# On-chip transposes of the normalised rows and the softmax weights moved to float32r through aliased SBUF tensors, with an in-kernel comparison against the float32 transpose

A Trainium2 kernel in raw Bass, reviewed for correctness before it was run.

## The reference

~~~python
import numpy as np
import jax
import jax.numpy as jnp
def _softmax(x, axis=-1):
    return jax.nn.softmax(x, axis=axis)
def _gelu(x):
    return jax.nn.gelu(x, approximate=True)
def _silu(x):
    return jax.nn.silu(x)
def _sigmoid(x):
    return jax.nn.sigmoid(x)
def _layernorm(x, axis=-1, eps=1e-05):
    m = jnp.mean(x, axis=axis, keepdims=True)
    v = jnp.var(x, axis=axis, keepdims=True)
    return (x - m) / jnp.sqrt(v + eps)
def _scatter_add(tgt, idx, src, axis=0):
    return tgt.at[idx].add(src)
def _segment_sum(src, seg, n):
    return jax.ops.segment_sum(src, seg, n)
kernel_name = 'mk_adaln_d1_jaxref_r4_24379b'
def setup_inputs(seed: int=0):
    np.random.seed(seed)
    _w = jnp.asarray
    def _L0_attn_setup():
        import jax, jax.numpy as jnp
        import numpy as np
        H = 1024
        D = H // 4
        key = jax.random.key(seed)
        k1, k2, k3, k4, k5 = jax.random.split(key, 5)
        x = jax.random.normal(k1, (4, 1024, H), dtype=jnp.float32)
        s_in = 1.0 / np.sqrt(H)
        Wqkv = jax.random.normal(k2, (H, 3 * D), dtype=jnp.float32) * s_in
        bqkv = jax.random.normal(k3, (3 * D,), dtype=jnp.float32) * 0.01
        Wo = jax.random.normal(k4, (D, H), dtype=jnp.float32) * (1.0 / np.sqrt(D))
        bo = jax.random.normal(k5, (H,), dtype=jnp.float32) * 0.01
        return {'x': x, 'Wqkv': Wqkv, 'bqkv': bqkv, 'Wo': Wo, 'bo': bo}
    _L0_attn_in = _L0_attn_setup()
    def _L0_ffn_setup():
        import jax, jax.numpy as jnp
        import numpy as np
        LORA_RANK = 16
        LORA_ALPHA = 16
        LORA_SCALE = LORA_ALPHA / LORA_RANK
        key = jax.random.key(seed)
        k1, k2, k3, k4, k5 = jax.random.split(key, 5)
        B, S, D_IN, D_OUT, N_LORA, R = (8, 512, 1024, 1024, 3, LORA_RANK)
        std = 1.0 / np.sqrt(D_IN)
        x = jax.random.normal(k1, (B, S, D_IN), dtype=jnp.float32)
        weight = jax.random.truncated_normal(k2, -3.0, 3.0, (D_OUT, D_IN), dtype=jnp.float32) * std
        bias = jax.random.normal(k3, (D_OUT,), dtype=jnp.float32) * 0.01
        lora_A = jax.random.normal(k4, (N_LORA, R, D_IN), dtype=jnp.float32) * std
        lora_B = jax.random.normal(k5, (N_LORA, D_OUT, R), dtype=jnp.float32) * 0.02
        lora_start_indices = jnp.arange(4, dtype=jnp.int64) * 2
        return {'x': x, 'weight': weight, 'bias': bias, 'lora_A': lora_A, 'lora_B': lora_B, 'lora_start_indices': lora_start_indices}
    _L0_ffn_in = _L0_ffn_setup()
    _L0_c = _w((lambda *s: np.random.randn(*s).astype(np.float32) * 0.05)(4, 1024))
    _L0_wmod = _w((lambda *s: np.random.randn(*s).astype(np.float32) * 0.05)(1024, 6 * 1024) * 1024 ** (-0.5))
    _d = {'L0_attn_x': _L0_attn_in['x'], 'L0_attn_Wqkv': _L0_attn_in['Wqkv'], 'L0_attn_bqkv': _L0_attn_in['bqkv'], 'L0_attn_Wo': _L0_attn_in['Wo'], 'L0_attn_bo': _L0_attn_in['bo'], 'L0_ffn_weight': _L0_ffn_in['weight'], 'L0_ffn_bias': _L0_ffn_in['bias'], 'L0_ffn_lora_A': _L0_ffn_in['lora_A'], 'L0_ffn_lora_B': _L0_ffn_in['lora_B'], 'L0_ffn_lora_start_indices': _L0_ffn_in['lora_start_indices'], 'L0_c': _L0_c, 'L0_wmod': _L0_wmod}
    _x0 = _d['L0_attn_x']
    _d['L0_attn_x'] = jax.random.normal(jax.random.fold_in(jax.random.key(seed), 1), (4, 1024, 1024), dtype=_x0.dtype)
    del _x0
    return _d
def reference(L0_attn_x, L0_attn_Wqkv, L0_attn_bqkv, L0_attn_Wo, L0_attn_bo, L0_ffn_weight, L0_ffn_bias, L0_ffn_lora_A, L0_ffn_lora_B, L0_ffn_lora_start_indices, L0_c, L0_wmod):
    def _L0_attn_ref(x, Wqkv, bqkv, Wo, bo):
        import jax, jax.numpy as jnp
        import numpy as np
        H = 1024
        D = H // 4
        B, S, C = x.shape
        d = C // 4
        qkv = jnp.einsum('bsc,cf->bsf', x, Wqkv) + bqkv
        qkv = qkv.reshape(B, S, 3, d)
        q, k, v = (qkv[:, :, 0], qkv[:, :, 1], qkv[:, :, 2])
        scale = 1.0 / jnp.sqrt(jnp.float32(d)).astype(x.dtype)
        attn = jnp.einsum('bqd,bkd->bqk', q, k) * scale
        attn = jax.nn.softmax(attn, axis=-1)
        out = jnp.einsum('bqk,bkd->bqd', attn, v)
        return jnp.einsum('bqd,dc->bqc', out, Wo) + bo
    def _L0_ffn_ref(x, weight, bias, lora_A, lora_B, lora_start_indices):
        import jax, jax.numpy as jnp
        import numpy as np
        LORA_RANK = 16
        LORA_ALPHA = 16
        LORA_SCALE = LORA_ALPHA / LORA_RANK
        y = jnp.einsum('bsd,od->bso', x, weight) + bias
        B = x.shape[0]
        seg = jnp.searchsorted(lora_start_indices, jnp.arange(B), side='right') - 1
        adapter_idx = jnp.clip(seg - 1, 0, lora_A.shape[0] - 1)
        A = lora_A[adapter_idx]
        Bw = lora_B[adapter_idx]
        lo = jnp.einsum('bsr,bor->bso', jnp.einsum('bsd,brd->bsr', x, A), Bw) * LORA_SCALE
        use_lora = (seg > 0)[:, None, None]
        return y + jnp.where(use_lora, lo, jnp.zeros((), dtype=y.dtype))
    x = L0_attn_x
    mod = (_silu(L0_c) @ L0_wmod).reshape(L0_c.shape[0], 6, 1, -1)
    sa, ca, ga, sb, cb, gb = (mod[:, 0], mod[:, 1], mod[:, 2], mod[:, 3], mod[:, 4], mod[:, 5])
    ga = (2 * (ga >= 0) - 1) * jnp.maximum(jnp.abs(ga), 0.25)
    gb = (2 * (gb >= 0) - 1) * jnp.maximum(jnp.abs(gb), 0.25)
    h = _layernorm(x, axis=-1) * (1 + ca) + sa
    x = x + ga * _L0_attn_ref(h, L0_attn_Wqkv, L0_attn_bqkv, L0_attn_Wo, L0_attn_bo)
    h = _layernorm(x, axis=-1) * (1 + cb) + sb
    x = x + gb * _L0_ffn_ref(h, L0_ffn_weight, L0_ffn_bias, L0_ffn_lora_A, L0_ffn_lora_B, L0_ffn_lora_start_indices)
    return x
_drawn_inputs = setup_inputs
def setup_inputs(seed=0):
    import zlib
    import numpy as np
    out = dict(_drawn_inputs(seed))
    spreads = {}
    factors = {'L0_attn_Wqkv': 3.772,
     'L0_attn_bqkv': 8.0,
     'L0_attn_Wo': 3.732,
     'L0_attn_bo': 64.0,
     'L0_ffn_bias': 64.0,
     'L0_ffn_lora_A': 4.094,
     'L0_ffn_lora_B': 4.12}
    for name, (base, spread) in spreads.items():
        noise = np.random.default_rng([zlib.crc32(name.encode()), seed]).standard_normal(out[name].shape)
        drawn = base * np.exp(spread * noise) if base else spread * noise
        out[name] = jnp.asarray(drawn.astype(out[name].dtype))
    for name, factor in factors.items():
        out[name] = (out[name] * factor).astype(out[name].dtype)
    return out
~~~

## The kernel before

This version passed the check below.

Parts that the change does not touch are left out, as marked.

~~~python
from contextlib import ExitStack
import numpy as np
import concourse.bass as bass
from concourse import mybir
F32 = mybir.dt.float32
F32R = mybir.dt.float32r
I32 = mybir.dt.int32
ALU = mybir.AluOpType
ACT = mybir.ActivationFunctionType
AX_X = mybir.AxisListType.X
P = 128
B, S, H = 4, 1024, 1024
D = H // 4
CT = H // P
DT = D // P
BANK = 512
CHUNK = 512
QT = S // P
MODS = 6
CA, SA, GA, SB, CB, GB = range(MODS)
MOD_COLUMN = (1, 0, 2, 3, 4, 5)
PARTS = ((1, 0), (1, 1), (2, 0), (2, 1), (0, 0), (0, 1))
STATS = 5
ROWS = 4
GA_ROW, BO_ROW, GB_ROW, BIAS_ROW = range(ROWS)
NL, RANK = 3, 16
LO_ROW = 64
EPS = 1e-5
SCALE = float(D) ** -0.5
LAST = B - 1
# ... lines 31 to 47 left out
PE_ORDER = [
# ... lines 49 to 186 left out
ACT_ORDER = [
# ... lines 188 to 247 left out
DVE_ORDER = [
# ... lines 249 to 360 left out
SP_ORDER = [
# ... lines 362 to 401 left out
POOL_ORDER = [
# ... lines 403 to 419 left out
    ("YS", 1, 1, 1, 0), ("YS", 1, 1, 1, 1), ("R2", 2, 0, 1, 0), ("R2", 2, 0, 1, 1), ("RS2", 11), ("YS", 2, 0, 0, 0),
    ("R2", 2, 1, 0, 0), ("YS", 2, 0, 0, 1), ("YS", 2, 0, 1, 0), ("R2", 2, 1, 0, 1), ("RS2", 12), ("R2", 2, 1, 1, 0),
    ("YS", 2, 0, 1, 1), ("RS2", 13), ("R2", 2, 1, 1, 1), ("YS", 2, 1, 0, 0), ("RS2", 14), ("R2", 3, 0, 0, 0),
    ("YS", 2, 1, 0, 1), ("YS", 2, 1, 1, 0), ("R2", 3, 0, 0, 1), ("R2", 3, 0, 1, 0), ("YS", 2, 1, 1, 1),
    ("R2", 3, 0, 1, 1), ("YS", 3, 0, 0, 0), ("YS", 3, 0, 0, 1), ("R2", 3, 1, 0, 0), ("RS2", 15), ("R2", 3, 1, 0, 1),
    ("YS", 3, 0, 1, 0), ("R2", 3, 1, 1, 0), ("YS", 3, 0, 1, 1), ("YS", 3, 1, 0, 0), ("R2", 3, 1, 1, 1),
    ("YS", 3, 1, 0, 1), ("YS", 3, 1, 1, 0), ("YS", 3, 1, 1, 1),
]
def build_block(nc, x, x_cols, wqkv, wo, w2t_in, lora_a, lora_b, starts, wmod, small_in, consts_in, pick_in, y):
    with ExitStack() as ctx:
        def sb(name, shape, dt=F32, at=ctx):
            return at.enter_context(nc.sbuf_tensor(name, shape, dt))
        def sem(name):
            return ctx.enter_context(nc.semaphore(name))
        x1_dram = nc.dram_tensor("x1_dram", [B * S, H], F32, kind="Internal").ap()
        stats_dram = nc.dram_tensor("stats_dram", [2 * B, 8, P], F32, kind="Internal").ap()
        rows_dram = nc.dram_tensor("rows_dram", [ROWS * B * CT, P], F32, kind="Internal").ap()
        pair = {n: ctx.enter_context(nc.psum_tensor(f"pair{n}", [P, 2 * BANK], F32)) for n in "ABCD"}
        consts = sb("consts", [P, P + B + 1])
        ident, sel, which = consts[:, 0:P], consts[:, P:P + B], consts[:, P + B:P + B + 1]
        small = sb("small", [P, CT * B + 3 * DT + 2 * CT])
        cT = small[:, 0:CT * B]
        bqkvT = small[:, CT * B:CT * B + 3 * DT]
        boT = small[:, CT * B + 3 * DT:CT * B + 3 * DT + CT]
        biasT = small[:, CT * B + 3 * DT + CT:CT * B + 3 * DT + 2 * CT]
        modT = sb("modT", [P, MODS, B, CT])
        bias_qkv = sb("bias_qkv", [P, 3 * DT, B])
        bo_b = sb("bo_b", [P, CT, B])
        stat = sb("stat", [P, 2, 2, 4])
        lines = sb("lines", [3 * B * CT, P])
        rows_sb, stat_sb = lines[0:2 * B * CT, :], lines[2 * B * CT:2 * B * CT + QT, :]
        row_cols = sb("row_cols", [P, ROWS, B, CT])
        picked = sb("picked", [P, B])
        bn = sb("bn", [P, 2, 2, 6])
        mv = sb("mv", [P, 2, 2])
        rstd = sb("rstd", [P, 2, 2])
        power = sb("power", [P, 4])
        eps = sb("eps", [P, 4])
        var = sb("var", [P, 4])
        fence = sb("fence", [P, 1])
        neg_max = sb("neg_max", [P, QT])
        total = sb("total", [P, QT])
        r_total = sb("r_total", [P, QT])
        xs = sb("xs", [P, 2, H])
        bc = xs[:, 1, :]
        with ExitStack() as early:
            z_cols = [sb("z0_cols", [P, CT, CHUNK], at=early)]
        h_lo = [sb("h0_lo", [P, CT, CHUNK], F32R)]
        h_hi = [sb("h0_hi", [P, CT, CHUNK], F32R)]
        start_i = sb("start_i", [P, B], I32)
        scT = sb("scT", [P, CT * B + 28])
        sign = sb("sign", [P, B * CT])
        c_exp, size = sign, cT
        start_f = sb("start_f", [P, B])
        le = sb("le", [P, B, B])
        s1 = sb("s1", [P, B])
        s2 = sb("s2", [P, B])
        s3 = sb("s3", [P, B])
        with ExitStack() as early:
            z_cols.append(sb("z1_cols", [P, CT, CHUNK], at=early))
        h_lo.append(sb("h1_lo", [P, CT, CHUNK], F32R))
        h_hi.append(sb("h1_hi", [P, CT, CHUNK], F32R))
        pt_hi, pt_lo = h_hi[1], h_lo[1]
        with ExitStack() as first:
            w_hi = sb("w_hi", [P, CT, 3 * D], F32R, at=first)
            w_lo = sb("w_lo", [P, CT, 3 * D], F32R, at=first)
            with ExitStack() as early:
                wm = [sb(f"wm{i}", [P, H], at=early) for i in range(4)]
            wo_hi = sb("wo_hi", [P, DT, H], F32R, at=first)
            wo_lo = sb("wo_lo", [P, DT, H], F32R, at=first)
            probs = sb("probs", [P, 2, S], at=first)
            row_bc = sb("row_bc", [P, H], at=first)
            mod_rows = row_bc
            xr = sb("xr", [P, 2, H], at=first)
            with ExitStack() as early:
                w_raw = [sb(f"w_raw{i}", [P, CT, D], at=early) for i in (0, 2, 1)]
                w_raw = [w_raw[0], w_raw[2], w_raw[1]]
            q_hi = sb("q_hi", [P, DT, S], F32R, at=first)
            q_lo = sb("q_lo", [P, DT, S], F32R, at=first)
            k_lo = sb("k_lo", [P, DT, S], F32R, at=first)
            with ExitStack() as early:
                wm += [sb(f"wm{i}", [P, H], at=early) for i in (4, 5, 6, 7)]
            k_hi = sb("k_hi", [P, DT, S], F32R, at=first)
            v_hi = sb("v_hi", [P, QT, D], F32R, at=first)
            v_lo = sb("v_lo", [P, QT, D], F32R, at=first)
        wo_raw = [xr, probs, probs, probs]
        rows_at = [xs[:, 0, :], probs[:, 0, :], probs[:, 1, :], xr[:, 0, :], xr[:, 1, :]]
        w2t = sb("w2t", [P, 2, 2 * BANK])
        w_sum = sb("w_sum", [P, 2, 2 * BANK])
# ... lines 509 to 596 left out
        pt_lo_made = sem("pt_lo_made")
        pv_done = sem("pv_done")
        o_hi_made = sem("o_hi_made")
        o_lo_made = sem("o_lo_made")
        o_done = sem("o_done")
        residual_made = sem("residual_made")
        x1_made = sem("x1_made")
        picks_made = sem("picks_made")
        pick_done = sem("pick_done")
        picked_made = sem("picked_made")
        lora_done = sem("lora_done")
        w_sum_made = sem("w_sum_made")
        w2_hi_made = sem("w2_hi_made")
        w2_lo_made = sem("w2_lo_made")
        f_done = sem("f_done")
        residual2_made = sem("residual2_made")
        y_gated = sem("y_gated")
        y_made = sem("y_made")
        def round_of(n):
            return n // 4, n // 2 % 2, n % 2
        def stat_place(b, t):
            return (t % STATS, 1 + t // STATS) if b == 0 else (0, 2 + 8 * (b - 1) + t + 1)
        def wm_slot(n):
            return n if n < 8 else (n - 8) % 6 if n < 16 else n % 4
        def wm_turn(n):
            return sum(wm_slot(k) == wm_slot(n) for k in range(n + 1))
        def wm_before(n):
            return max((k for k in range(n) if wm_slot(k) == wm_slot(n)), default=-1)
        def f_no(b, j, h, p):
            return 8 * b + 4 * j + 2 * h + p
        def res_turn(b, j):
            return 2 * b + j
        def wait(eng, s, value):
            if value > 0:
                eng.wait_ge(s, value)
        def wait_emptied(eng, before):
            if before is None:
                return
# ... lines 635 to 667 left out
            else:
                eng.wait_ge(y_gated, f_no(*i) + 1)
        def h_tile(h, n, half):
            _, j, r = round_of(n)
            return h[j][:, 4 * half:4 * half + 4, 2 * r * P:2 * (r + 1) * P]
        block = ctx.enter_context(nc.Block())
        @block.sync
        def _(sp):
            def step(what, i):
                if what == "Lsm":
                    sp.dma_start(small[:, :], small_in).then_inc(ld_small, 16)
# ... lines 679 to 710 left out
                elif what == "LT":
                    b, j, k = i
                    if b > 0:
                        sp.wait_ge(k_done, 4 * b - 2 + 2 * j)
                        sp.wait_ge(q_done, 4 * b - 2 + 2 * j)
                        sp.wait_ge(v_done, 4 * b - 2 + 2 * j)
                        if j == 1:
                            sp.wait_ge(pv_done, 4 * b)
                    c2 = slice(2 * k, 2 * k + 2)
                    sp.dma_start(z_cols[j][:, c2, :], x_cols[b, j, :, c2, :]).then_inc(ld_cols[j][k], 16)
                elif what == "LX":
                    n = i[0]
# ... lines 723 to 728 left out
                    for k in range(2):
                        t = 4 * j + 2 * r + k
                        sp.wait_ge(st_x1[k], 16 * (4 * b + t // 2 + 1))
                        row = b * S + t * P
                        sp.dma_start(xs[:, k, :], x1_dram[row:row + P, :]).then_inc(ld_xs[k], 16)
                elif what == "RS_":
                    g = i[0]
# ... lines 736 to 770 left out
                elif what == "LPK":
                    sp.wait_ge(k_done, 4 * B)
                    sp.wait_ge(q_done, 4 * B)
                    sp.wait_ge(v_done, 4 * B)
                    sp.dma_start(pick[:, :, :], pick_in.rearrange("s p n -> p s n")).then_inc(ld_pick, 16)
                elif what in ("LG2", "LR2"):
# ... lines 777 to 788 left out
                elif what == "LW2":
                    b, n = i
                    if b == 0 and n < 2:
                        sp.wait_ge(k_done, 4 * B)
                        sp.wait_ge(q_done, 4 * B)
                        sp.wait_ge(v_done, 4 * B)
                    wait(sp, w_sum_made, 8 * b + n - 1)
                    sp.dma_start(w2t[:, n % 2, :], w2t_in[n]).then_inc(ld_w2t[n % 2], 16)
# ... lines 797 to 810 left out
        @block.gpsimd
        def _(pool):
            nc.gpsimd.memset(power[:, :], -0.5).then_inc(g_step, 1)
            nc.gpsimd.memset(eps[:, :], EPS).then_inc(g_step, 1)
            pool.dma_start(start_i[:, :], starts.partition_broadcast(P)).then_inc(ld_starts, 16)
            def step(what, i):
                if what == "RS":
                    b, j = i
                    pool.wait_ge(stat_made, QT * b + 4 * j + 4)
                    wait(pool, rstd_made, 2 * b + j)
                    nc.gpsimd.tensor_tensor(var[:, :], stat[:, j, 1, :], eps[:, :], ALU.add).then_inc(var_eps, 1)
                    pool.wait_ge(var_eps, 2 * b + j + 1)
                    nc.gpsimd.tensor_tensor(stat[:, j, 1, :], var[:, :], power[:, :], ALU.pow).then_inc(rstd_made, 1)
                elif what == "RS2":
                    n = i[0]
                    pool.wait_ge(mv_made, 2 * n + 2)
                    nc.gpsimd.tensor_tensor(rstd[:, 0, :], mv[:, :, 1], eps[:, 0:2], ALU.add).then_inc(var_eps, 1)
                    pool.wait_ge(var_eps, 2 * B + n + 1)
                    nc.gpsimd.tensor_tensor(rstd[:, 1, :], rstd[:, 0, :], power[:, 0:2], ALU.pow).then_inc(rstd_made, 1)
                elif what == "RA":
# ... lines 831 to 833 left out
                    xt = xr[:, t % 2, :]
                    nc.gpsimd.tensor_tensor(xt, xt, row_bc[:, :], ALU.add).then_inc(residual_made, 1)
                elif what == "X1S":
                    b, t = i
# ... lines 838 to 840 left out
                elif what == "R2":
# ... lines 842 to 846 left out
                    row = row2_bc[:, h * BANK:(h + 1) * BANK].unsqueeze(1).to_broadcast([P, 2, BANK])
                    nc.gpsimd.tensor_tensor(rt, rt, row, ALU.add).then_inc(residual2_made, 1)
                elif what == "YS":
                    b, j, h, p = i
# ... lines 851 to 862 left out
        def _(act):
            def step(what, i, ps):
# ... lines 865 to 890 left out
                elif what == "HH":
# ... lines 892 to 894 left out
                    for ct in range(2 * k, 2 * k + 2):
                        nc.scalar.activation(h_hi[j][:, ct, :], z_cols[j][:, ct, :], ACT.Copy,
                                             scale=modT[:, CA, b, ct:ct + 1]).then_inc(h0_hi_made, 1)
                elif what == "RC":
                    g = i[0]
# ... lines 900 to 904 left out
                elif what == "AF":
# ... lines 906 to 909 left out
                    for cc in range(4):
                        ct = 4 * half + cc
                        part = ps[:, cc * 2 * P:(cc + 1) * 2 * P]
                        nc.scalar.activation(part, part, ACT.Identity, bias=modT[:, SB, b, ct:ct + 1],
                                             scale=modT[:, CB, b, ct:ct + 1]).then_inc(h_affine, 1)
                    act.wait_ge(h_affine, 4 * (2 * n + half) + 4)
                    nc.scalar.activation(h_tile(h_hi, n, half), ps[:, :].rearrange("p (c n) -> p c n", c=4),
                                         ACT.Copy).then_inc(h_hi_made, 1)
                elif what in ("QH", "KH"):
                    b, j, m = i
                    done, made, dst, col = ((q_done, q_hi_made, q_hi, 0) if what == "QH"
                                            else (k_done, k_hi_made, k_hi, DT))
                    act.wait_ge(done, 4 * b + 2 * j + m + 1)
                    act.wait_ge(bias_made, 1)
                    nc.scalar.activation(dst[:, m, j * CHUNK:(j + 1) * CHUNK], ps[:, m * BANK:(m + 1) * BANK],
                                         ACT.Identity, bias=bias_qkv[:, col + m, b:b + 1]).then_inc(made, 1)
                elif what == "VH":
                    b, j, p = i
                    act.wait_ge(v_done, 4 * b + 2 * j + p + 1)
                    nc.scalar.activation(v_hi[:, 4 * j + 2 * p:4 * j + 2 * p + 2, :],
                                         ps[:, p * BANK:(p + 1) * BANK].rearrange("p (t n) -> p t n", t=2),
# ... lines 931 to 983 left out
        def _(dve):
            chain = [0]
            def link(ins):
                chain[0] += 1
                ins.then_inc(v_step, 1)
                dve.wait_ge(v_step, chain[0])
            def step(what, i, ps):
                if what == "SI":
# ... lines 992 to 994 left out
                    link(nc.vector.reciprocal(c_exp[:, :], c_exp[:, :]))
                    nc.vector.tensor_tensor(scT[:, 0:CT * B], cT, c_exp[:, :], ALU.mult).then_inc(c_ready, 1)
                elif what == "MM":
                    s = i[0]
# ... lines 999 to 1004 left out
                    if s in (CA, CB):
                        nc.vector.tensor_scalar(dst, src, 1.0, None, ALU.add).then_inc(mod_made, 1)
                    elif s in (SA, SB):
                        nc.vector.tensor_copy(dst, src).then_inc(mod_made, 1)
                    else:
# ... lines 1010 to 1017 left out
                        if s == GA:
                            nc.vector.scalar_tensor_tensor(out, sign[:, :], -1.0, size, ALU.add,
                                                           ALU.mult).then_inc(row_cols_made, 1)
                            nc.vector.memset(fence[:, :], 0.0).then_inc(mod_made, 1)
                        else:
                            link(nc.vector.scalar_tensor_tensor(out, sign[:, :], -1.0, size, ALU.add, ALU.mult))
                            nc.vector.tensor_tensor(row_cols[:, BIAS_ROW, :, :], row_cols[:, GB_ROW, :, :],
                                                    biasT.unsqueeze(1).to_broadcast([P, B, CT]),
                                                    ALU.mult).then_inc(row_cols_made, 1)
                            nc.vector.memset(fence[:, :], 0.0).then_inc(mod_made, 1)
                elif what == "BO":
# ... lines 1029 to 1032 left out
                    nc.vector.tensor_tensor(row_cols[:, BO_ROW, :, :], row_cols[:, GA_ROW, :, :],
                                            bo_b[:, :, :].rearrange("p c b -> p b c"), ALU.mult).then_inc(wo_row_made, 1)
                elif what == "BQ":
                    dve.wait_ge(bias_done, 1)
                    link(nc.vector.tensor_tensor(bias_qkv[:, :, :], ps[:, 0:3 * DT * B].rearrange("p (f b) -> p f b", b=B),
                                                 bqkvT.unsqueeze(2).to_broadcast([P, 3 * DT, B]), ALU.add))
                    nc.vector.tensor_scalar(bias_qkv[:, 0:DT, :], bias_qkv[:, 0:DT, :], SCALE, None,
                                            ALU.mult).then_inc(bias_made, 1)
                elif what == "WQL":
                    part, half = i
# ... lines 1043 to 1045 left out
                    if part == 0:
                        nc.vector.scalar_tensor_tensor(w_lo[:, c4, cols], w_raw[part][:, c4, :], SCALE,
                                                       w_hi[:, c4, cols].bitcast(F32), ALU.mult, ALU.subtract).then_inc(w_lo_made, 1)
                    else:
                        nc.vector.tensor_tensor(w_lo[:, c4, cols], w_raw[part][:, c4, :], w_hi[:, c4, cols].bitcast(F32),
                                                ALU.subtract).then_inc(w_lo_made, 1)
                elif what == "ST":
                    b, t = i
                    place, turn = stat_place(b, t)
                    dve.wait_ge(ld_rows[place], 16 * turn)
                    if b > 0:
                        dve.wait_ge(stat_turned, 2 * (b - 1) + t // 4 + 1)
# ... lines 1058 to 1062 left out
                elif what == "Z":
# ... lines 1064 to 1069 left out
                    dve.wait_ge(ld_bc, 16 * (q + 1))
                    nc.vector.tensor_tensor(z, z, mean, ALU.subtract).then_inc(z_centred, 1)
                    dve.wait_ge(z_centred, 4 * q + k + 1)
                    nc.vector.tensor_tensor(z, z, over, ALU.mult).then_inc(z_made, 1)
                elif what == "HL":
                    b, j, k = i
                    q = 2 * b + j
                    for ct in range(2 * k, 2 * k + 2):
                        dve.wait_ge(h0_hi_made, 8 * q + ct + 1)
                        nc.vector.scalar_tensor_tensor(h_lo[j][:, ct, :], z_cols[j][:, ct, :],
                                                       modT[:, CA, b, ct:ct + 1], h_hi[j][:, ct, :].bitcast(F32),
                                                       ALU.mult, ALU.subtract).then_inc(h0_lo_made, 1)
                elif what == "ST2":
                    n = i[0]
                    for k in range(2):
                        dve.wait_ge(ld_xs[k], 16 * (n + 1))
                        for half in range(2):
                            nc.vector.bn_stats(bn[:, k, half, :], xs[:, k, half * BANK:(half + 1) * BANK]).then_inc(bn_made, 1)
                    dve.wait_ge(bn_made, 4 * n + 4)
                    nc.vector.memset(fence[:, :], 0.0)
                    for k in range(2):
                        nc.vector.bn_aggr(mv[:, k, :], bn[:, k, :, :].rearrange("p h n -> p (h n)")).then_inc(mv_made, 1)
                elif what == "NM":
                    n = i[0]
                    dve.wait_ge(rstd_made, 2 * B + n + 1)
                    for k in range(2):
                        nc.vector.tensor_scalar(xs[:, k, :], xs[:, k, :], mv[:, k, 0:1], rstd[:, 1, k:k + 1],
                                                ALU.subtract, ALU.mult).then_inc(x_normed, 1)
                elif what == "HL2":
                    n, half = i
                    dve.wait_ge(h_hi_made, 2 * n + half + 1)
                    nc.vector.tensor_tensor(h_tile(h_lo, n, half), ps[:, :].rearrange("p (c n) -> p c n", c=4),
                                            h_tile(h_hi, n, half).bitcast(F32), ALU.subtract).then_inc(h_lo_made, 1)
                elif what in ("QL", "KL"):
                    b, j, m = i
                    hi_made, made, hi, lo, col = ((q_hi_made, q_lo_made, q_hi, q_lo, 0) if what == "QL"
                                                  else (k_hi_made, k_lo_made, k_hi, k_lo, DT))
                    where = (slice(None), m, slice(j * CHUNK, (j + 1) * CHUNK))
                    dve.wait_ge(hi_made, 4 * b + 2 * j + m + 1)
                    nc.vector.scalar_tensor_tensor(lo[where], ps[:, m * BANK:(m + 1) * BANK],
                                                   bias_qkv[:, col + m, b:b + 1], hi[where].bitcast(F32),
                                                   ALU.add, ALU.subtract).then_inc(made, 1)
                elif what == "VL":
                    b, j, p = i
                    dve.wait_ge(v_hi_made, 4 * b + 2 * j + p + 1)
                    where = (slice(None), slice(4 * j + 2 * p, 4 * j + 2 * p + 2), slice(None))
                    nc.vector.tensor_tensor(v_lo[where], ps[:, p * BANK:(p + 1) * BANK].rearrange("p (t n) -> p t n", t=2),
                                            v_hi[where].bitcast(F32), ALU.subtract).then_inc(v_lo_made, 1)
                elif what == "GT":
                    b, d = i
# ... lines 1120 to 1123 left out
                    raw = wo_raw[b][:, d, :]
                    nc.vector.tensor_tensor(raw, raw, row_bc[:, :], ALU.mult).then_inc(wo_gated, 1)
                elif what == "WL":
                    b, d = i
                    dve.wait_ge(wo_hi_made, DT * b + d + 1)
                    nc.vector.tensor_tensor(wo_lo[:, d, :], wo_raw[b][:, d, :], wo_hi[:, d, :].bitcast(F32),
                                            ALU.subtract).then_inc(wo_lo_made, 1)
                elif what == "MX":
                    b, t = i
                    dve.wait_ge(s_done, QT * b + t + 1)
                    nc.vector.tensor_reduce(neg_max[:, t:t + 1], ps[:, :], AX_X, ALU.max, negate=True).then_inc(max_made, 1)
                elif what == "PL":
                    b, t = i
# ... lines 1137 to 1140 left out
                    nc.vector.tensor_tensor(pt_lo[where], ps[:, :].rearrange("p (k q) -> p k q", q=P),
                                            pt_hi[where].bitcast(F32), ALU.subtract).then_inc(pt_lo_made, 1)
                elif what == "OL":
                    b, j, m = i
                    dve.wait_ge(o_hi_made, 4 * b + 2 * j + m + 1)
                    where = (slice(None), m, slice(j * CHUNK, (j + 1) * CHUNK))
                    nc.vector.tensor_tensor(q_lo[where], ps[:, m * BANK:(m + 1) * BANK],
                                            q_hi[where].bitcast(F32), ALU.subtract).then_inc(o_lo_made, 1)
                elif what == "X1":
                    b, t = i
# ... lines 1151 to 1154 left out
                    nc.vector.scalar_tensor_tensor(xt, ps[:, :], r_total[:, t:t + 1], xt, ALU.mult,
                                                   ALU.add).then_inc(x1_made, 1)
                elif what == "ZL":
                    dve.wait_ge(k_done, 4 * B)
                    dve.wait_ge(q_done, 4 * B)
                    dve.wait_ge(v_done, 4 * B)
                    nc.vector.memset(a_raw[:, :], 0.0).then_inc(zeroed, 1)
                    nc.vector.memset(b_raw[:, :], 0.0).then_inc(zeroed, 1)
                elif what == "TLL":
# ... lines 1164 to 1177 left out
                    nc.vector.tensor_tensor(a_stack[LO_ROW:, :], a_raw[LO_ROW:, :], a_stack[LO_ROW:, :].bitcast(F32),
                                            ALU.subtract).then_inc(lora_lo, 1)
                    dve.wait_ge(lora_hi, 2)
                    nc.vector.tensor_tensor(b_stack[LO_ROW:, :], b_raw[LO_ROW:, :], b_stack[LO_ROW:, :].bitcast(F32),
                                            ALU.subtract).then_inc(lora_lo, 1)
                elif what == "PK":
                    b = i[0]
# ... lines 1185 to 1187 left out
                    for side in range(2):
                        nc.vector.tensor_scalar(pick_b[:, side, :], pick[:, side, :], picked[:, b:b + 1], None,
                                                ALU.mult).then_inc(picks_made, 1)
                elif what == "WS":
                    b, n = i
# ... lines 1193 to 1195 left out
                    dve.wait_ge(ld_w2t[slot], 16 * (4 * b + n // 2 + 1))
                    nc.vector.tensor_tensor(w_sum[:, slot, :], w2t[:, slot, :], ps[:, :], ALU.add).then_inc(w_sum_made, 1)
                elif what == "WL2":
                    b, n = i
                    h, cp = n // 4, n % 4
                    where = (slice(None), slice(2 * cp, 2 * cp + 2), slice(None))
                    dve.wait_ge(w2_hi_made, 8 * b + n + 1)
                    nc.vector.tensor_tensor(w2_lo[h][where], w_sum[:, n % 2, :].rearrange("p (c n) -> p c n", c=2),
                                            w2_hi[h][where].bitcast(F32), ALU.subtract).then_inc(w2_lo_made, 1)
                elif what == "FG":
                    b, j, h, p = i
                    n = f_no(b, j, h, p)
                    dve.wait_ge(f_done, n + 1)
                    dve.wait_ge(ld_gate2, 16 * (b + 1))
                    wait(dve, y_made, n)
                    gate = gate_bc[:, h * BANK:(h + 1) * BANK].unsqueeze(1).to_broadcast([P, 2, BANK])
                    nc.vector.tensor_tensor(gated[:, :].rearrange("p (t n) -> p t n", t=2),
                                            ps[:, :].rearrange("p (t n) -> p t n", t=2), gate, ALU.mult).then_inc(y_gated, 1)
                elif what == "FA":
                    b, j, h, p = i
                    n = f_no(b, j, h, p)
                    slot = 2 * h + p
                    dve.wait_ge(y_gated, n + 1)
                    dve.wait_ge(residual2_made, n + 1)
                    nc.vector.tensor_tensor(res[:, slot, :], res[:, slot, :], gated[:, :], ALU.add).then_inc(y_made, 1)
            nc.vector.memset(scT[:, :], 0.0).then_inc(zeroed, 1)
            for what, i, p in DVE_ORDER:
                step(what, i, pair[p] if p else None)
        @block.tensor
        def _(pe):
            def product3(out, left, right, first, last):
                nc.tensor.matmul(out, left[0], right[0], start=first, stop=False)
                nc.tensor.matmul(out, left[0], right[1], start=False, stop=False)
                return nc.tensor.matmul(out, left[1], right[0], start=False, stop=last)
            def both(hi, lo, *where):
                return hi[(slice(None),) + where], lo[(slice(None),) + where]
            def step(what, i, ps, before):
                wait_emptied(pe, before)
                if what == "DC":
                    k = i[0]
                    if k == 0:
                        pe.wait_ge(c_ready, 1)
                    pe.wait_ge(ld_wm[wm_slot(k)], 16)
                    for ct in range(CT):
                        last = nc.tensor.matmul(ps[:, ct * B:(ct + 1) * B], wm[wm_slot(k)][:, ct * P:(ct + 1) * P],
                                                scT[:, k * B:(k + 1) * B], start=(k == 0 and ct == 0), stop=(k == CT - 1),
                                                skip_group_check=True)
                    last.then_inc(mod_used, 1)
                elif what == "M":
                    s, hf = i
                    for k in range(4 * hf, 4 * hf + 4):
                        n = CT * s + k
                        q = 32 * (k % 4)
# ... lines 1249 to 1261 left out
                elif what == "RT0":
# ... lines 1263 to 1265 left out
                    nc.tensor.transpose(ps[0:QT, 0:P], stat[:, j, :, :].rearrange("p k t -> p (k t)"),
                                        ident).then_inc(stat_turned, 1)
                elif what == "SAW":
                    pe.wait_ge(mod_made, 2)
# ... lines 1270 to 1276 left out
                elif what == "RT":
# ... lines 1278 to 1282 left out
                    elif g == 1:
                        pe.wait_ge(wo_row_made, 1)
                        cols = row_cols[:, BO_ROW, :, :].rearrange("p b c -> p (b c)")
                    else:
                        pe.wait_ge(row_cols_made, 2)
                        cols = row_cols[:, GB_ROW:BIAS_ROW + 1, :, :].rearrange("p k b c -> p (k b c)")
                    nc.tensor.transpose(ps[0:(1, 1, 2)[g] * B * CT, 0:P], cols, ident).then_inc(rows_turned, 1)
                elif what == "TWO":
                    pe.wait_ge(ld_wo, 16)
                    pe.wait_ge(bias_made, 1)
                    for ct in range(CT):
                        for d in range(DT):
                            last = nc.tensor.matmul(ps[:, ct * B:(ct + 1) * B], wo_raw[0][:, d, ct * P:(ct + 1) * P],
                                                    bias_qkv[:, 2 * DT + d, :], start=(d == 0), stop=(d == DT - 1))
                    last.then_inc(wo_turned, 1)
                elif what == "T":
                    n, half = i
                    pe.wait_ge(x_normed, 2 * n + 2)
                    for cc in range(4):
                        for k in range(2):
                            ct = 4 * half + cc
                            last = nc.tensor.transpose(ps[:, (2 * cc + k) * P:(2 * cc + k + 1) * P],
                                                       xs[:, k, ct * P:(ct + 1) * P], ident)
                    last.then_inc(h_turned, 1)
                elif what in ("Q", "K"):
                    b, j, m = i
                    if b == 0:
                        pe.wait_ge(w_lo_made, 6 if what == "Q" else 2)
                    at = (0 if what == "Q" else D) + m * P
                    for ct in range(CT):
                        if b + j + m == 0 and what == "K":
                            pe.wait_ge(h0_lo_made, ct + 1)
                        elif ct == 0:
                            pe.wait_ge(h0_lo_made, 16 * b + 8 * j + 8)
                        last = product3(ps[:, m * BANK:(m + 1) * BANK], both(w_hi, w_lo, ct, slice(at, at + P)),
                                        both(h_hi[j], h_lo[j], ct, slice(None)), ct == 0, ct == CT - 1)
                    last.then_inc(q_done if what == "Q" else k_done, 1)
                elif what == "V":
                    b, j, p = i
                    pe.wait_ge(h0_lo_made, 16 * b + 8 * j + 8)
                    if b == 0:
                        pe.wait_ge(w_lo_made, 4)
                    for t in range(2 * p, 2 * p + 2):
                        for ct in range(CT):
                            last = product3(ps[:, t * D:(t + 1) * D], both(h_hi[j], h_lo[j], ct, slice(t * P, (t + 1) * P)),
                                            both(w_hi, w_lo, ct, slice(2 * D, 3 * D)), ct == 0, ct == CT - 1)
                    last.then_inc(v_done, 1)
                elif what == "S":
                    b, t = i
                    pe.wait_ge(q_lo_made, 4 * b + 2 * (t // 4) + 2)
                    pe.wait_ge(k_lo_made, 4 * b + 4)
                    for half in range(2):
                        for d in range(DT):
                            last = product3(ps[:, half * BANK:(half + 1) * BANK], both(q_hi, q_lo, d, slice(t * P, (t + 1) * P)),
                                            both(k_hi, k_lo, d, slice(half * BANK, (half + 1) * BANK)), d == 0, d == DT - 1)
                    last.then_inc(s_done, 1)
                elif what == "PT":
                    b, t = i
                    pe.wait_ge(exp_made, QT * b + t + 1)
                    for k in range(QT):
                        last = nc.tensor.transpose(ps[:, k * P:(k + 1) * P], probs[:, t % 2, k * P:(k + 1) * P], ident)
                    last.then_inc(pt_done, 1)
                elif what == "PV":
                    b, j, m = i
                    pe.wait_ge(v_lo_made, 4 * (b + 1))
                    pe.wait_ge(pt_lo_made, QT * b + 4 * j + 4)
                    for k in range(QT):
                        last = product3(ps[:, m * BANK:(m + 1) * BANK], both(v_hi, v_lo, k, slice(m * P, (m + 1) * P)),
                                        both(pt_hi, pt_lo, k, slice(None)), k == 0, k == QT - 1)
                    last.then_inc(pv_done, 1)
                elif what == "O":
                    b, t = i
                    pe.wait_ge(o_lo_made, 4 * b + 2 * (t // 4) + 2)
                    pe.wait_ge(wo_lo_made, DT * (b + 1))
                    for half in range(2):
                        cols = slice(half * BANK, (half + 1) * BANK)
                        for d in range(DT):
                            last = product3(ps[:, cols], both(q_hi, q_lo, d, slice(t * P, (t + 1) * P)),
                                            both(wo_hi, wo_lo, d, cols), d == 0, d == DT - 1)
# ... lines 1362 to 1394 left out
def kernel(**inputs):
# ... lines 1396 to 1399 left out
    def give(name, a):
        a = np.ascontiguousarray(a)
        arrays[f"in_{name}"] = a
        args.append(nc.dram_tensor(f"in_{name}", a.shape, mybir.dt.from_np(a.dtype), kind="ExternalInput").ap())
# ... lines 1404 to 1424 left out
    out = nc.dram_tensor("out_y", (B * S, H), F32, kind="ExternalOutput").ap()
# ... lines 1426 to 1429 left out
~~~

## The change

The change runs the tensor-engine transposes of `xs` and `probs` as float32r instead of float32, to make them cheaper. It allocates `ident_bits`, `xs_bits` and `probs_bits`, frees each at once, and lets `consts`, `xs` and `probs` take the same bytes, so the same data is readable under the other dtype without a rounding copy. The first `T` step transposes four blocks both ways. The Vector engine takes the largest absolute difference per partition, multiplies it by 2^30 and adds it to the first gated tile, so exact transposes add zero and any lost bit becomes visible.

~~~diff
--- before.py
+++ after.py
@@ -434,8 +434,10 @@
         x1_dram = nc.dram_tensor("x1_dram", [B * S, H], F32, kind="Internal").ap()
         stats_dram = nc.dram_tensor("stats_dram", [2 * B, 8, P], F32, kind="Internal").ap()
         rows_dram = nc.dram_tensor("rows_dram", [ROWS * B * CT, P], F32, kind="Internal").ap()
         pair = {n: ctx.enter_context(nc.psum_tensor(f"pair{n}", [P, 2 * BANK], F32)) for n in "ABCD"}
+        with ExitStack() as early:
+            ident_bits = sb("ident_bits", [P, P], F32R, at=early)
         consts = sb("consts", [P, P + B + 1])
         ident, sel, which = consts[:, 0:P], consts[:, P:P + B], consts[:, P + B:P + B + 1]
         small = sb("small", [P, CT * B + 3 * DT + 2 * CT])
         cT = small[:, 0:CT * B]
@@ -456,11 +458,14 @@
         power = sb("power", [P, 4])
         eps = sb("eps", [P, 4])
         var = sb("var", [P, 4])
         fence = sb("fence", [P, 1])
+        unlike = sb("unlike", [P, 1])
         neg_max = sb("neg_max", [P, QT])
         total = sb("total", [P, QT])
         r_total = sb("r_total", [P, QT])
+        with ExitStack() as early:
+            xs_bits = sb("xs_bits", [P, 2, H], F32R, at=early)
         xs = sb("xs", [P, 2, H])
         bc = xs[:, 1, :]
         with ExitStack() as early:
             z_cols = [sb("z0_cols", [P, CT, CHUNK], at=early)]
@@ -486,8 +491,10 @@
             with ExitStack() as early:
                 wm = [sb(f"wm{i}", [P, H], at=early) for i in range(4)]
             wo_hi = sb("wo_hi", [P, DT, H], F32R, at=first)
             wo_lo = sb("wo_lo", [P, DT, H], F32R, at=first)
+            with ExitStack() as early:
+                probs_bits = sb("probs_bits", [P, 2, S], F32R, at=early)
             probs = sb("probs", [P, 2, S], at=first)
             row_bc = sb("row_bc", [P, H], at=first)
             mod_rows = row_bc
             xr = sb("xr", [P, 2, H], at=first)
@@ -611,8 +618,10 @@
         f_done = sem("f_done")
         residual2_made = sem("residual2_made")
         y_gated = sem("y_gated")
         y_made = sem("y_made")
+        both_turned = sem("both_turned")
+        compared = sem("compared")
         def round_of(n):
             return n // 4, n // 2 % 2, n % 2
         def stat_place(b, t):
             return (t % STATS, 1 + t // STATS) if b == 0 else (0, 2 + 8 * (b - 1) + t + 1)
@@ -1096,8 +1105,18 @@
                         nc.vector.tensor_scalar(xs[:, k, :], xs[:, k, :], mv[:, k, 0:1], rstd[:, 1, k:k + 1],
                                                 ALU.subtract, ALU.mult).then_inc(x_normed, 1)
                 elif what == "HL2":
                     n, half = i
+                    if n == 0 and half == 0:
+                        dve.wait_ge(both_turned, 1)
+                        for done in (k_done, q_done, v_done):
+                            dve.wait_ge(done, 4 * LAST + 2)
+                        one = z_cols[0][:, 0, :]
+                        link(nc.vector.tensor_copy(one, ps[:, 0:BANK]))
+                        link(nc.vector.tensor_tensor(one, one, ps[:, BANK:2 * BANK], ALU.subtract))
+                        link(nc.vector.scalar_tensor_tensor(one, one, -1.0, one, ALU.mult, ALU.max))
+                        link(nc.vector.tensor_reduce(unlike[:, :], one, AX_X, ALU.max))
+                        nc.vector.tensor_scalar(unlike[:, :], unlike[:, :], float(2 ** 30), None, ALU.mult).then_inc(compared, 1)
                     dve.wait_ge(h_hi_made, 2 * n + half + 1)
                     nc.vector.tensor_tensor(h_tile(h_lo, n, half), ps[:, :].rearrange("p (c n) -> p c n", c=4),
                                             h_tile(h_hi, n, half).bitcast(F32), ALU.subtract).then_inc(h_lo_made, 1)
                 elif what in ("QL", "KL"):
@@ -1216,8 +1235,11 @@
                     n = f_no(b, j, h, p)
                     slot = 2 * h + p
                     dve.wait_ge(y_gated, n + 1)
                     dve.wait_ge(residual2_made, n + 1)
+                    if n == 0:
+                        dve.wait_ge(compared, 1)
+                        link(nc.vector.tensor_scalar(gated[:, :], gated[:, :], unlike[:, :], None, ALU.add))
                     nc.vector.tensor_tensor(res[:, slot, :], res[:, slot, :], gated[:, :], ALU.add).then_inc(y_made, 1)
             nc.vector.memset(scT[:, :], 0.0).then_inc(zeroed, 1)
             for what, i, p in DVE_ORDER:
                 step(what, i, pair[p] if p else None)
@@ -1226,8 +1248,10 @@
             def product3(out, left, right, first, last):
                 nc.tensor.matmul(out, left[0], right[0], start=first, stop=False)
                 nc.tensor.matmul(out, left[0], right[1], start=False, stop=False)
                 return nc.tensor.matmul(out, left[1], right[0], start=False, stop=last)
+            def turn(out, rows):
+                return nc.tensor.transpose(out.bitcast(F32R), rows, ident_bits[:, :])
             def both(hi, lo, *where):
                 return hi[(slice(None),) + where], lo[(slice(None),) + where]
             def step(what, i, ps, before):
                 wait_emptied(pe, before)
@@ -1297,13 +1321,19 @@
                     last.then_inc(wo_turned, 1)
                 elif what == "T":
                     n, half = i
                     pe.wait_ge(x_normed, 2 * n + 2)
+                    if n == 0 and half == 0:
+                        for ct in range(4):
+                            cols = slice(ct * P, (ct + 1) * P)
+                            turn(ps[:, cols], xs_bits[:, 0, cols])
+                            last = nc.tensor.transpose(ps[:, BANK + ct * P:BANK + (ct + 1) * P], xs[:, 0, cols], ident)
+                        last.then_inc(both_turned, 1)
+                        pe.wait_ge(compared, 1)
                     for cc in range(4):
                         for k in range(2):
                             ct = 4 * half + cc
-                            last = nc.tensor.transpose(ps[:, (2 * cc + k) * P:(2 * cc + k + 1) * P],
-                                                       xs[:, k, ct * P:(ct + 1) * P], ident)
+                            last = turn(ps[:, (2 * cc + k) * P:(2 * cc + k + 1) * P], xs_bits[:, k, ct * P:(ct + 1) * P])
                     last.then_inc(h_turned, 1)
                 elif what in ("Q", "K"):
                     b, j, m = i
                     if b == 0:
@@ -1339,9 +1369,9 @@
                 elif what == "PT":
                     b, t = i
                     pe.wait_ge(exp_made, QT * b + t + 1)
                     for k in range(QT):
-                        last = nc.tensor.transpose(ps[:, k * P:(k + 1) * P], probs[:, t % 2, k * P:(k + 1) * P], ident)
+                        last = turn(ps[:, k * P:(k + 1) * P], probs_bits[:, t % 2, k * P:(k + 1) * P])
                     last.then_inc(pt_done, 1)
                 elif what == "PV":
                     b, j, m = i
                     pe.wait_ge(v_lo_made, 4 * (b + 1))
~~~

## The check

The check is the build for the chip, then a run in the instruction-level simulator with its race detector on. The run must end, and the outputs must be finite and agree with the reference within bounds. The ways it can end:

A. it passes
B. a data race: two accesses to the same memory (SBUF, PSUM or DRAM) that nothing orders, a PSUM bank conflict among them
C. a semaphore race: a wait that different increments can meet, or an increment or clear that is not ordered with a wait and can change what the wait sees
D. deadlock or hang: instructions wait on each other for ever, whether the build finds the cycle, the simulator stops, or the run times out
E. NaN or inf turns up in an output or on the way
F. wrong values: finite, but they differ from the reference by more than the check allows
G. a read of memory that was never written or still holds another tile's data, or an access out of bounds
H. the build refuses the kernel: no space, an operand or instruction that the hardware rules do not allow, or a check of the builder such as low-precision accumulation
I. the chip stops the program with an error

## The review, before the run

**Aliases.** `ident_bits` (512 B per partition) is freed just before `consts`, whose first `P` columns are `ident`. `xs_bits` and `probs_bits` have the shapes of the tensors that follow them. The kernel already relies on the same free-then-allocate order, for example with `z0_cols` and `h0_lo`, so equal start addresses are expected. What is new is that data flows through the alias: bytes written through `xs` are read through `xs_bits`, which has no writer of its own. A simulator with flat memory sees the data. A check keyed on tensor identity would not.

**Space.** The large tensors of the first phase total 208,896 B: `xs` 8,192, four h tiles 65,536, and the `first` stack 135,168. The small ones come to about 3,872 B with 32-byte padding. Adding `unlike` gives about 212,800 B of about 208 KiB. This is tight but fits. The early tensors add no peak.

**Ordering of the aliased reads.** `T` still waits `x_normed` at `2 * n + 2`, and `PT` still waits `exp_made`. The identity was loaded long before. The increments that release `xs` and `probs` (`h_turned`, `pt_done`) still sit on the last transpose. Safe.

**Scratch `one`.** It is `z_cols[0][:, 0, :]`, the same bytes as `h_lo[0][:, 0, :]`. Its last readers are Q, K and V of (3, 0). Each of those counters reaches 4*3+2 = 14 there, matching `dve.wait_ge(done, 4 * LAST + 2)`. The ACT reads of `z_cols[0]` ended before `HL`, which waited on `h0_hi_made`. The later `h_lo` write comes after the linked reduce on the same engine. Safe.

**PSUM.** The float32r copies fill bank 0 and the float32 copies bank 1 of the pair, and `both_turned` is on the last transpose. The PE executes in order, so one increment covers all eight. The Vector engine reads one PSUM operand per instruction. Every link waits, so `compared` fires after both banks have been read. The PE waits `compared` before it rewrites them, and ACT waits on `h_turned`, which comes later. No bank conflict.

**Semaphores.** `both_turned` and `compared` each receive one increment and are waited at 1. `h_lo_made` and `h_turned` counts are unchanged. `FA` waits on `compared` before it reads `unlike`, and its in-place add is linked before `res` is updated. `gated` is not rewritten until `y_made` moves.

**Deadlock.** This is the main structural doubt. The PE now stops inside `T` (0, 0) until the Vector engine reaches `HL2` (0, 0). Any Vector step listed before `HL2` that needs a PE step listed after `T` would close a cycle. So would a Vector step that needs an ACT step listed after `AF` (0, 0). Q, K and V of (3, 0) must also precede `T` (0, 0) on the PE. That is likely, because `xs[:, 1, :]` is `bc`, which stays busy until the last `Z`. The order tables are not shown, so the first two conditions cannot be closed from the code.

**Numerics.** The PSUM page of the Trainium skill says transposes write the input dtype uncast, and its DMA page says a float32r source is read as float32. Both favour bit-exact movement, which makes `unlike` zero. If the simulator rounded on the float32r store, a difference near 2^-12 times 2^30 would wreck the first output tile. The abs form `max(-x, x)` and the [P, 1] scalar add are correct.

**Build rules.** Input and output dtypes of the transpose match through `out.bitcast(F32R)`, and counts are 128 and contiguous. A rule that float32r operands come from a rounding producer would find no producer for the aliases. Whether it accepts that is not shown.

**Least trust.** `pe.wait_ge(compared, 1)` in the middle of `T`, against the unseen Vector order, followed by the exactness of the float32r transpose.

Chances: A 52%, B 3%, C 1%, D 15%, E 2%, F 12%, G 7%, H 7%, I 1%.

Forecast: A

## The result

The version read memory that it had not written, or went out of bounds.

~~~text
RuntimeError: Attempt to read data for sbuf tensor ident_bits (id: 6) accessed memory that's potentially conflicting with
  - consts (line 431, 
~~~

## Why

**The fault.** Three lines create names that are read but never written: `ident_bits = sb("ident_bits", [P, P], F32R, at=early)`, and the matching lines for `xs_bits` and `probs_bits`. Each is freed when its `early` stack closes, and `consts`, `xs` and `probs` then take those bytes. The names are new and the diff is whole, so it shows every use of them. All uses are reads, inside `turn` or as its `rows` argument. The data gets into the bytes only through `consts`, `xs` and `probs`.

**Order of events.**
1. The identity is loaded through `consts`, so the bytes hold data written under that name.
2. The first read of `ident_bits` comes from a `PT` step, not from the comparison in `T`. `T` waits on `x_normed`, and its rows come from `x1_dram` after `st_x1`. Those rows need `X1`, which needs `O`, then `PV`, which waits on `pt_lo_made`. That needs `PT`.
3. That `turn` reads `ident_bits[:, :]`. The simulator finds the bytes claimed by another tensor and refuses: `Attempt to read data for sbuf tensor ident_bits (id: 6) accessed memory that's potentially conflicting with` `- consts`.

The in-kernel comparison through `both_turned`, `compared` and `unlike` never ran, so it showed nothing about exactness.

**Why older overlaps pass.** The version before has the same free-then-allocate shape: `z0_cols` is freed before `h0_lo` is allocated at the same size. The allocations shown all precede the instructions, so overlap alone cannot be what is refused. The difference is the writer. In each batch `LT` writes `z_cols[j]` under its own name before `Z`, `HH` and `HL` read it, although from the second batch on those bytes hold what was last written through `h_lo[j]`. A name that overwrites before it reads is accepted. `ident_bits` never overwrites. That the checker goes by the last writer is an inference from these two cases.

**Repair.** None is shown. A small one drops the three `_bits` tensors and takes the float32r view from the owning tensor: `ident`, `xs` and `probs`, each with `.bitcast(F32R)`, in the calls of `turn`. The kernel already uses this form in the other direction, in `h_hi[j][:, ct, :].bitcast(F32)`, and the change uses it on PSUM in `out.bitcast(F32R)`. The read would then belong to the tensor that wrote the bytes, so this would cure the ownership fault rather than hide it. Not run. Whether the builder accepts an SBUF float32 tensor viewed as float32r for a tensor-engine operand is not shown. Going back to `nc.tensor.transpose` with `ident` and the float32 rows restores the `T` and `PT` reads of the passing version.

**Lines with no part in it.** The scratch `one` in `HL2`, the waits on `LAST`, the `FA` addition and both new semaphores are not involved.

**Not settled.** The message is cut short, so it does not show the instruction or any further owners. Whether the new wait on `compared` in `T` fits the order tables, whether float32r transposes come out bit-exact, and whether the result would then meet the bounds are all not run.

## On a chip

Probably only the checker objects: nothing shown suggests that the chip tracks which named tensor owns SBUF bytes, and a read at the same address would return what `consts` put there. This rests on the code's allocation order; the message proves an overlap but not equal start addresses. The PSUM page of the Trainium skill says that transposes write the input dtype uncast, which favours exact results, but no chip run is shown.

## The review in hindsight

The review held the cause and put it aside. It wrote that `xs_bits` "has no writer of its own" and that "A check keyed on tensor identity would not" see the data. It then gave G 7% and put the least trust in `pe.wait_ge(compared, 1)`.

The step that went wrong is the weighing. The precedent, "The kernel already relies on the same free-then-allocate order, for example with `z0_cols` and `h0_lo`, so equal start addresses are expected.", supports equal addresses and no more, and the review said that data flowing through the alias was new. It then gave a low chance to the check it had named, although ending G lists a read of memory that "still holds another tile's data". An overlap accepted for reuse is no evidence that passing data from one name to another is accepted.

The visible code separates the two. `LT` issues `sp.dma_start(z_cols[j][:, c2, :], ...)` for each batch, so `z_cols` is refilled under its own name before `Z`, `HH` and `HL` read it, whereas the diff holds no write to `ident_bits`, `xs_bits` or `probs_bits`.

The paragraph on the ordering of the aliased reads closed with "Safe.", and nothing in the run contradicts that for ordering. It did not settle ownership, which was the property in doubt. The deadlock worry concerned a step that the run never reached.

## What to carry to other kernels

When a change lets two named tensors share bytes, list the writers of each name. An on-chip name that is read and never written, as `ident_bits` is here, can be a fault for a simulator that tracks ownership, however well semaphores order the accesses. An existing overlap that passes is a precedent only if it moves data the same way: refilling a region before reading it differs from reading what another name wrote. An in-kernel self-check tells nothing when an earlier use of the same path stops the run, so find which use of the new path comes first.
